# A change to a kernel

A Trainium2 kernel in raw Bass. Each change is traced through the code before it is run; then its result is given, and at the end why.

## The inputs

From the reference program:

~~~python
kernel_name = 'mk_cond_seq_d4_seqx_r8_f69d2c'
~~~

The reference program's inputs, by name, type and shape:

~~~text
x: float32 [64, 32, 128]
condB_safetyscore: float32 [64]
itok_B_6_14: int32 [64]
itok_B_0_7: int32 [64]
condB_theta: float32 [64]
condB_phi: float32 [64]
L0_cond_U: float32 [128, 32]
L0_cond_V: float32 [128, 32]
L0_cond_safety_bias: float32 [128]
L0_cond_gate_w1: float32 [32, 128]
L0_cond_gate_b1: float32 [32]
L0_cond_gate_w2: float32 [1, 32]
L0_cond_gate_b2: float32 [1]
L0_cond_resp_w: float32 [128, 32]
L0_cond_resp_b: float32 [128]
L1_cond_ln_g: float32 [128]
L1_cond_ln_b: float32 [128]
L1_cond_subj_emb: float32 [32, 64]
L1_cond_hyp_w1: float32 [64, 128]
L1_cond_hyp_b1: float32 [128]
L1_cond_hyp_w2: float32 [128, 128]
L1_cond_hyp_b2: float32 [128]
L1_cond_sty_w1: float32 [128, 64]
L1_cond_sty_b1: float32 [64]
L1_cond_sty_w2: float32 [64, 256]
L1_cond_sty_b2: float32 [256]
L1_cond_router_w: float32 [128, 8]
L1_cond_exp_w1: float32 [8, 128, 512]
L1_cond_exp_b1: float32 [8, 512]
L1_cond_exp_w2: float32 [8, 512, 128]
L1_cond_exp_b2: float32 [8, 128]
L2_cond_Wi: float32 [8, 128, 512]
L2_cond_bi: float32 [8, 512]
L2_cond_Wo: float32 [8, 512, 128]
L2_cond_bo: float32 [8, 128]
L2_cond_gamma: float32 [8, 128]
L2_cond_beta: float32 [8, 128]
~~~

## The kernel

This version passes the check below. Parts that the changes do not touch are left out, as marked.

~~~python
import concourse.bass as bass
from concourse import mybir
from contextlib import ExitStack
import itertools
F32, BF16, F16, I32 = mybir.dt.float32, mybir.dt.bfloat16, mybir.dt.float16, mybir.dt.int32
ALU, ACT, AX = mybir.AluOpType, mybir.ActivationFunctionType, mybir.AxisListType
P = 128
D = 128
NS, T = 64, 32
NT = NS * T
TILES = NT // P
SPT = P // T
GT = 4
GROUPS = TILES // GT
GW = GT * P
SPG = GT * SPT
R = 32
PK = 8
VO = 64
E = 8
FF = 512
FC = FF // P
SUBJ, SE, SH = 32, 64, 128
NB1 = 2 * TILES + E - 1
NB2 = (NS + E * (SPT - 1)) // SPT
LAG = 2
LEAD = 3
EARLY = 4
RING = 4
CHUNK = 13
FINISH = {10: (0,), 11: (1,), 13: (2,), 14: (3,), 15: (4,), 16: (5,), 17: (6,), 18: (7,), 19: (8,), 21: (9,)}
TURN_LATE = 2
SKIP = 2 * NT
EPS_GS, EPS_LN, EPS_T, EPS_SP, EPS_L2 = 1e-8, 1e-5, 1e-8, 1e-8, 1e-12
PI = 3.141592653589793
PI2_HI, PI2_LO = 6.28125, 2 * PI - 6.28125
ROUND = 12582912.0
ROUNDP = 128.0 * ROUND
LOWEST = -3.0e38
def cond_seq_kernel(nc, x, score, ids1, ids2, theta, phi, U, V, safety_bias, gate_w1, gate_b1, gate_w2,
# ... lines 41 to 44 left out
    with ctx:
        def sb(name, shape, dt=F32):
            return ctx.enter_context(nc.sbuf_tensor(name, shape, dt))
        def sem(name):
            return ctx.enter_context(nc.semaphore(name))
# ... lines 50 to 59 left out
        boT = sb("boT", [P, NB2])
        gb = sb("gb", [P, NB2, 2, D])
        QU = sb("QU", [P, P])
        QV = sb("QV", [P, P])
        half = sb("half", [P, P])
        gram = sb("gram", [P, P])
        PANEL = (PK + 1) * R
# ... lines 67 to 112 left out
        after = sb("after", [P, P], BF16)
# ... lines 114 to 121 left out
        pidxi = sb("pidxi", [P, 1], I32)
        mhalf = sb("mhalf", [P, 4])
        ringq = sb("ringq", [1, 2, RING])
        iob = sb("iob", [P, NB1])
        sstep = sb("sstep", [P, TILES])
        big = sb("big", [P, 4 * NT])
        tiles_of = lambda a: a.rearrange("p (i d) -> p i d", d=D)
        X = tiles_of(big[:, 0:NT])
        xT = big[:, NT:2 * NT]
        x1r = sb("x1r", [P, TILES, D])
        gates = sb("gates", [P, 2, TILES])
        spare = sb("spare", [P, D])
        h0 = tiles_of(big[:, 2 * NT:3 * NT])
        hT = big[:, 3 * NT:4 * NT]
        sq = tiles_of(xT)
        hrow = X
        hdram = nc.dram_tensor("h_rows", [NT, D], F32).ap()
        edram = nc.dram_tensor("expert_rows", [NB1 * P, D], F32).ap()
# ... lines 140 to 164 left out
        M = sb("M", [D, D])
# ... lines 166 to 233 left out
        st2, mv2 = sb("st2", [P, 2, 6]), sb("mv2", [P, NB2, 2])
        ve2, rs2 = (sb(n, [P, NB2]) for n in ("ve2", "rs2"))
        YF = 3 * NT + P
        yc, ysn, btmp0, btmp1 = (big[:, YF + k * D:YF + (k + 2) * D].rearrange("p (j d) -> p j d", d=D) for k in (0, 2, 4, 6))
        x2 = big[:, YF + 8 * D:YF + (8 + RING) * D].rearrange("p (r d) -> p r d", d=D)
        yn = w2[:].rearrange("p e c d -> p (e c d)")[:, 0:NB2 * D].rearrange("p (j d) -> p j d", d=D)
        yo = w1[:].rearrange("p e f -> p (e f)")[:, 0:NB2 * D].rearrange("p (j d) -> p j d", d=D)
        ps = [ctx.enter_context(nc.psum_tensor(f"bank{i}", [P, 512], F32)) for i in range(8)]
        def registers(engine, row, top):
            return nc.values_load_multi_w_load_instructions(row, (engine,), min_val=0, max_val=top,
                                                             skip_runtime_bounds_check_because="clamped where it is made")[1]
        ON_ACT, ON_PE, ON_SP = mybir.EngineType.Activation, mybir.EngineType.PE, mybir.EngineType.SP
        def vec(v, n=P):
            return v.rearrange("(p o) -> p o", o=1)
        IDS = [(id2row[:], ids2.partition_broadcast(NS)), (id2[:], vec(ids2)), (id1[:], ids1.partition_broadcast(SUBJ))]
        SMALL = [(gw1[:], gate_w1), (rw[:], resp_w), (gb2[:], gate_b2.partition_broadcast(NS)),
# ... lines 250 to 258 left out
        ROWS = [(brow[:, 0, :], exp_b1), (brow[:, 1, :], bi), (bo8[:], bo)]
        FIRST_IOTAS = [(pidxi[:], [[0, 1]], 0, 1), (qio[:], [[1, SPT], [0, T]], 0, 0), (io64[:], [[1, NS]], 0, 0),
                       (pidx[:], [[0, 1]], 0, 1), (tokv[:], [[0, T]], 0, T)]
        SORT_IOTAS = [(iob[:], [[1, NB1]], 0, 0), (sstep[:], [[SPT, TILES]], 0, 0)]
        IOTAS = [(io88[:], [[1, SPT], [SPT, NB2]], 0, 0), (sback[:], [[0, 1]], -NS, 1), (tokb2[:], [[0, T]], -SKIP, T),
# ... lines 264 to 267 left out
        GS_BUSY, LOGIT_BUSY, STYLE_BUSY, MAP_BUSY = 2, 11, 1, 5
        GS_XT = (8, 9, 10, 11, 12, 13, 14, 16, 17, 18, 19, 20, 21, 21, 22, 22)
        GS_MLP = (13, 18, 20, 22, 25, 27)
        GS_RESP = (24, 26, 28, 29)
        RESP_BANK = (1, 2, 6, 7)
        CT_BANK = (4, 5, 1, 2)
        C_BANK = (0, 3, 6, 7)
        N_SMALL, N_ROWS = len(SMALL), len(ROWS)
        N_FIRST = 3 + len(FIRST_IOTAS)
        N_MEAN = N_FIRST + 7
        N_SORT = N_MEAN + 3 + len(SORT_IOTAS)
        N_CONST = N_SORT + 12 + len(IOTAS)
        (ld_uv, ld_ids, ld_small, ld_w2, ld_w1, ld_wo, ld_rows, consts, act_own, dve_own, pool_own, gs_zero, gs_gram, gram_ready,
         gs_z, gs_rep, gs_outer, piv_ready, gs_root, gs_norm, t_ready, tn_ready, foldB_sb, gs_mask, pooled_sb, xt_ps, xt_sb, pooled_ps, sid_ready, side_ps, side_sb, crow_ready, fold_ps, fold_sb,
         style_exp, z_exp, str_in, str_ps, resp_ps, x1_ready, var_ready, std_ready, nmr_ready, h0A_ready, h0B_ready,
         ct_ps, c_ps, tvar_ps, sq_ready, tvar_ready, tstd_ready, h_scaled, h_ready, last_ready, key_ready, perm_ready, mapx_ps, mapx_ready, logit_ps, hrow_ps,
         hrow_sb, h_stored, logit_shift, logit_exp, onehots, rank_ps, places, eqb_ready, tok_ready, bexp2_ready, map_in,
         map_ps, map_ready, a2_ready, rank2_ps, oh88_ready, map2_ps, map2_ready, ang_ready, trig_ready,
         trig8_ready, trigt_ready, trig_ps, gb_ready, cst2_ready, x2pad_ready, abs_ready, lohi_ready, rows_ready, rows_zero, hgb_ready, bexp_ready, bias_ps, bias_ready, row_T_ps, row_T_sb,
         up_ps, hidA_sb, hidB_sb, down_ps, es_ready, x2_ready, xT2_ps, xT2_sb, up2_ps, hid2_sb, down2_ps,
         ve2_ready, rs2_ready, yo_ready, x_half, b_stats, b_aggr, n_yg, n_sum, turned, rested, half_stored) = map(sem, """
         ld_uv ld_ids ld_small ld_w2 ld_w1 ld_wo ld_rows consts act_own dve_own pool_own gs_zero gs_gram gram_ready
         gs_z gs_rep gs_outer piv_ready gs_root gs_norm t_ready tn_ready foldB_sb gs_mask pooled_sb xt_ps xt_sb pooled_ps sid_ready side_ps side_sb crow_ready fold_ps fold_sb style_exp z_exp
         str_in str_ps resp_ps x1_ready var_ready std_ready nmr_ready h0A_ready h0B_ready ct_ps c_ps tvar_ps
         sq_ready tvar_ready tstd_ready h_scaled h_ready last_ready key_ready perm_ready mapx_ps mapx_ready logit_ps hrow_ps hrow_sb h_stored logit_shift logit_exp
         onehots rank_ps places eqb_ready tok_ready bexp2_ready map_in map_ps map_ready a2_ready rank2_ps oh88_ready
         map2_ps map2_ready ang_ready trig_ready trig8_ready trigt_ready trig_ps gb_ready cst2_ready x2pad_ready abs_ready lohi_ready rows_ready rows_zero hgb_ready bexp_ready bias_ps bias_ready
         row_T_ps row_T_sb up_ps hidA_sb hidB_sb down_ps es_ready x2_ready xT2_ps
         xT2_sb up2_ps hid2_sb down2_ps ve2_ready rs2_ready yo_ready x_half b_stats b_aggr n_yg n_sum turned rested half_stored""".split())
        hg_ready = [sem(f"hg_ready{i}") for i in range(RING)]
        es_stored = [sem(f"es_stored{i}") for i in range(RING)]
        x_ready = [sem(f"x_ready{i}") for i in range(RING)]
        ylo_ready = [sem(f"ylo_ready{i}") for i in range(RING)]
        yhi_ready = [sem(f"yhi_ready{i}") for i in range(RING)]
        w1_ready = sem("w1_ready")
        b2_ready = [sem(f"b2_ready{i}") for i in range(RING)]
        wi_ready = [sem(f"wi_ready{i}") for i in range(RING)]
        yo_stored, last_stored = sem("yo_stored"), sem("last_stored")
        block = ctx.enter_context(nc.Block())
        def blocks(n, step):
            for j in range(n):
                step(j, j % RING)
        def g128(t, g):
            return t[:, g * GT:(g + 1) * GT]
        def up_weights2(e):
            return Wi[bass.ds(e, 1), :, :].rearrange("e d f -> (e d) f")
        def row_of(t, e):
            return t[:, bass.ds(e, 1), :].rearrange("p o d -> p (o d)")
        def over_tokens(g):
            return hT[:, g * GW:(g + 1) * GW].rearrange("p (s t) -> p s t", t=T), slice(g * SPG, (g + 1) * SPG)
        def spread(t, ss):
            return t[:, ss].unsqueeze(2).to_broadcast([P, SPG, T])
        @block.sync
        def _(sp):
            sp.dma_start(QU[:, 0:R], U).then_inc(ld_uv, 16)
            sp.dma_start(QV[:, VO:VO + R], V).then_inc(ld_uv, 16)
            for dst, src in IDS:
                sp.dma_start(dst, src).then_inc(ld_ids, 16)
            for dst, src in SMALL:
                sp.dma_start(dst, src).then_inc(ld_small, 16)
            for dst, src in ROWS:
                sp.dma_start(dst, src).then_inc(ld_rows, 16)
            sp.wait_ge(gs_zero, 1)
            for b in range(0, NB1, RING):
                n = min(RING, NB1 - b)
                sp.dma_start(edram[b * P:(b + n) * P, :].rearrange("(r p) d -> p r d", p=P), es[:, 0:n, :]).then_inc(rows_zero, 16)
            for r in range(RING):
                sp.wait_ge(x_ready[r], 16 * (TILES // RING))
            sp.dma_start(w2[:], exp_w2.rearrange("e (c p) d -> p e c d", p=P)).then_inc(ld_w2, 16)
            sp.dma_start(w1[:], exp_w1.rearrange("e d f -> d e f")).then_inc(ld_w1, 16)
            sp.dma_start(wo[:], Wo.rearrange("e (c p) d -> p e c d", p=P)).then_inc(ld_wo, 16)
            def norm_rows(j):
                e = expert2[j]
                for k, rows in enumerate((gamma2, beta2)):
                    sp.dma_start(gb[:, j, k, :],
                                 rows[bass.ds(e, 1), :].rearrange("e d -> (e d)").partition_broadcast(P)).then_inc(gb_ready, 16)
            sp.wait_ge(oh88_ready, 1)
            expert2 = registers(ON_SP, bex2i[0:1, 0:NB2], E - 1)
            for j in range(NB2):
                norm_rows(j)
            sp.wait_ge(rows_zero, 16 * ((NB1 + RING - 1) // RING))
            for g in range(GROUPS):
                sp.wait_ge(hrow_sb, g + 1)
                sp.dma_start(hdram[g * GW:(g + 1) * GW, :].rearrange("(i p) d -> p i d", p=P),
                             g128(hrow, g)).then_inc(h_stored, 16)
            some = []
            def bias_rows(b, r):
                if b % CHUNK == 0:
                    some[:] = registers(ON_SP, bexi[0:1, b:min(b + CHUNK, NB1)], E - 1)
                e = some[b % CHUNK]
                if b >= RING:
                    sp.wait_ge(es_ready, b - RING + 1)
                sp.dma_start(b2blk[:, r, :],
                             exp_b2[bass.ds(e, 1), :].rearrange("e d -> (e d)").partition_broadcast(P)).then_inc(b2_ready[r], 16)
            def store(b, r):
                sp.wait_ge(es_ready, b + 1)
                sp.dma_start(edram[b * P:(b + 1) * P, :], es[:, r % RING, :]).then_inc(es_stored[r % RING], 16)
            def first_weights2(b):
                e = expert2[b - NB1 + RING]
                sp.wait_ge(up_ps, b + 1)
                sp.dma_start(ws[:, b % RING, :], up_weights2(e)).then_inc(wi_ready[b % RING], 16)
            def step1(b, r):
                store(b, r)
                if NB1 - RING <= b + 1 < NB1:
                    first_weights2(b + 1)
                if b + RING < NB1:
                    bias_rows(b + RING, r)
            sp.wait_ge(places, 1)
            for b in range(RING):
                bias_rows(b, b)
            blocks(NB1, step1)
            def out_of_block(j):
                samples = nc.values_load_multi_w_load_instructions(samp[0:1, SPT * j:SPT * (j + 1)], (ON_SP,))[1]
                sp.wait_ge(yo_ready, j // 2 + 1)
                for q, sample in enumerate(samples[0:SPT if j < NB2 - 1 else SPT // 2]):
                    sp.dma_start(out[bass.ds(sample, 1), :, :].rearrange("s t d -> (s t) d"),
                                 yo[q * T:(q + 1) * T, j, :], bounds_check="skip_entire_dma").then_inc(yo_stored, 16)
            for j in range(1, NB2, 2):
                out_of_block(j)
            sp.wait_ge(yo_stored, 16 * (SPT * (NB2 // 2) - SPT // 2))
            sp.wait_ge(half_stored, 16 * (SPT // 2))
            sp.wait_ge(last_stored, 16 * (NB2 // 2))
        @block.gpsimd
        def _(pool):
            count = [0]
            def const(ins):
                count[0] += 1
                ins.then_inc(consts, 1)
                pool.wait_ge(consts, count[0])
# ... lines 397 to 406 left out
            def link(ins):
                steps[0] += 1
                ins.then_inc(pool_own, 1)
                pool.wait_ge(pool_own, steps[0])
# ... lines 411 to 428 left out
            def gather_x(i):
                if i >= RING:
                    pool.wait_ge(x_ready[i % RING], 16 * (i // RING))
                pool.indirect_dma_start(
                    out=X[:, i, :], out_offset=None, in_=x.rearrange("s t d -> (s t) d"),
                    in_offset=bass.IndirectOffsetOnAxis(ap=mapx[:, i:i + 1], axis=0)).then_inc(x_ready[i % RING], 16)
# ... lines 435 to 516 left out
            pool.wait_ge(map_ready, 1)
            def power(m, pairs):
                some = slice(2 * m, 2 * (m + pairs))
                pool.wait_ge(ve2_ready, m + pairs)
                pool.tensor_tensor(rs2[:, some], ve2[:, some], mhalf[:, 0:2 * pairs], ALU.pow).then_inc(rs2_ready, pairs)
            counts = []
            for b in range(NB1):
                if b >= RING:
                    pool.wait_ge(row_T_ps, b - RING + 1)
                pool.indirect_dma_start(
                    out=hg[:, b % RING, :], out_offset=None, in_=hdram,
                    in_offset=bass.IndirectOffsetOnAxis(ap=map1[:, b:b + 1], axis=0)).then_inc(hg_ready[b % RING], 16)
                if b == RING:
                    pool.wait_ge(lohi_ready, 1)
                if RING <= b < 3 * RING:
                    counts.append(pool.value_load(stores[0:1, b // RING - 1, b % RING:b % RING + 1], min_val=16, max_val=16 * (NB1 // RING + 1)))
                if b == NB1 - 1:
                    pool.memset(x2T[:, NT:NT + P], 0.0).then_inc(x2pad_ready, 1)
            def gather_y(i, k):
                done = (ylo_ready, yhi_ready)[k][i % RING]
                if i >= RING:
                    pool.wait_ge(done, 16 * (i // RING))
                pool.indirect_dma_start(
                    out=yg[:, i, k, :], out_offset=None, in_=edram,
                    in_offset=bass.IndirectOffsetOnAxis(ap=lohi[:, k, i:i + 1], axis=0)).then_inc(done, 16)
            def rows_out(j):
                pool.wait_ge(yo_ready, j // 2 + 1)
                pool.indirect_dma_start(
                    out=out.rearrange("s t d -> (s t) d"), in_=yo[:, j, :], in_offset=None,
                    out_offset=bass.IndirectOffsetOnAxis(ap=map2[:, j:j + 1], axis=0),
                    bounds_check=NT - 1, oob_is_err=False).then_inc(last_stored, 16)
            def rows_stored(k):
                for r in range(RING):
                    pool.wait_ge(es_stored[r], counts[k * RING + r])
                pool.sem_inc(rows_ready, 1)
                pool.wait_ge(rows_ready, k + 1)
            breaths = [0]
            def breath():
                breaths[0] += 1
                pool.memset(spare[:], 0.0).then_inc(rested, 1)
                pool.wait_ge(rested, breaths[0])
            rows_stored(0)
            for i in range(EARLY):
                gather_y(i, 0)
                if i % 2:
                    breath()
            rows_stored(1)
            for i in range(TILES):
                if i > RING:
                    pool.wait_ge(xT2_ps, i - RING)
                if i >= EARLY:
                    gather_y(i, 0)
                gather_y(i, 1)
                if i >= EARLY or i % 2:
                    breath()
                if i == 11:
                    power(0, 2)
                if i == 14:
                    power(2, 2)
            power(4, 2)
            rows_out(0)
            rows_out(2)
            power(6, 1)
            rows_out(4)
            rows_out(6)
            power(7, 1)
            rows_out(8)
            rows_out(10)
            power(8, 1)
            rows_out(12)
            power(9, 1)
            rows_out(14)
            rows_out(16)
            power(10, 1)
            rows_out(18)
            rows_out(20)
        @block.scalar
        def _(act):
            def token_std(g):
                ss = slice(g * SPG, (g + 1) * SPG)
                act.wait_ge(tvar_ready, g + 1)
                act.activation(trs[:, ss], tve[:, ss], ACT.Sqrt).then_inc(tstd_ready, 1)
            def square(g):
                act.wait_ge(c_ps, g + 1)
                act.activation(sq[:, g * GT:(g + 1) * GT, :], ps[C_BANK[g]][:].rearrange("p (i d) -> p i d", d=D),
                               ACT.Square).then_inc(sq_ready, 1)
            def layer_norm(g):
                act.wait_ge(nmr_ready, g + 1)
                for t in range(g * GT, g * GT + GT // 2):
                    last = act.activation(h0[:, t, :], x1r[:, t, 0:D], ACT.Identity, bias=nmr[:, t:t + 1],
                                          scale=rstd[:, t:t + 1])
                last.then_inc(h0A_ready, 1)
            def columns_of_x(g):
                act.wait_ge(xt_ps, g + 1)
                act.activation(xT[:, g * GW:(g + 1) * GW], ps[RESP_BANK[g]][:], ACT.Copy).then_inc(xt_sb, 1)
            def beside(i):
                if i == 14:
# ... lines 614 to 616 left out
                    act.activation(rwT[:], ps[5][0:R, P:2 * P], ACT.Copy)
                elif i == 15:
                    columns_of_x(0)
                elif i == 16:
                    act.activation(kut[:, 1, :], ps[5][0:R, 2 * P:3 * P], ACT.Copy)
                    act.activation(seN[:], ps[5][0:NS, 3 * P:3 * P + SE], ACT.Copy).then_inc(side_sb, 1)
                elif i == 17:
                    columns_of_x(1)
                elif i == 19:
                    act.wait_ge(side_ps, 2)
                    act.activation(kut[:, 0, :], ps[5][0:R, 2 * P:3 * P], ACT.Copy)
                    act.activation(seT[:], ps[5][0:SE, 0:NS], ACT.Copy).then_inc(side_sb, 1)
                elif i == 21:
                    act.wait_ge(side_ps, 3)
                    act.activation(hypT[:], ps[5][:, 0:NS], ACT.Relu, bias=col[:, c_hb1:c_hb1 + 1]).then_inc(side_sb, 1)
# ... lines 632 to 684 left out
            def rows_copy(g):
                act.wait_ge(hrow_ps, g + 1)
                act.activation(g128(hrow, g), ps[4 + g % 2][:].rearrange("p (i d) -> p i d", d=D),
                               ACT.Copy).then_inc(hrow_sb, 1)
# ... lines 689 to 701 left out
            def hidden(b, r):
                u = r % 2
                act.wait_ge(up_ps, b + 1)
                if b >= 2:
                    act.wait_ge(down_ps, b - 1)
                for c in range(FC // 2):
                    last = act.activation(hid[:, u, c, :], ps[2 + u][:, c * P:(c + 1) * P], ACT.Relu,
                                          bias=bh1[:, c, b:b + 1])
                last.then_inc(hidA_sb, 1)
                if b + RING - 1 < NB1:
                    weights1(b + RING - 1, (r + RING - 1) % RING)
            def weights1(b, r):
                if b % CHUNK == 0:
                    some[:] = registers(ON_ACT, bexi[0:1, b:min(b + CHUNK, NB1)], E - 1)
                e = some[b % CHUNK]
                if b >= RING:
                    act.wait_ge(up_ps, b - RING + 1)
                act.activation(ws[:, r, :], row_of(w1, e), ACT.Copy).then_inc(w1_ready, 1)
# ... lines 720 to 728 left out
            def columns2(i):
                act.wait_ge(xT2_ps, i + 1)
                if i == 0:
                    act.wait_ge(row_T_sb, NB1)
                act.activation(x2T[:, i * P:(i + 1) * P], ps[i % 2][:, 0:P], ACT.Copy).then_inc(xT2_sb, 1)
            def residual2(j, r):
                act.wait_ge(xT2_sb, min(j, TILES - 1) + 1)
                if j >= 2:
                    act.wait_ge(down2_ps, j - 1)
                act.activation(hgb[:, j % 2, :], x2T[:, bass.ds(starts2[j], P)], ACT.Identity, bias=boT[:, j:j + 1]).then_inc(hgb_ready, 1)
            def hidden2(j, r):
                u = r % 2
                act.wait_ge(up2_ps, j + 1)
                for c in range(FC):
                    last = act.activation(hid[:, u, c, :], ps[2 + 2 * (c // 2) + u][:, c % 2 * P:(c % 2 + 1) * P], ACT.Gelu,
                                          bias=bh2[:, c, j:j + 1])
                last.then_inc(hid2_sb, 1)
                if j + RING < NB2:
                    w = (NB1 + j) % RING
                    act.dma_start(ws[:, w, :], up_weights2(expert2[j + RING])).then_inc(wi_ready[w], 16)
            act.activation(gelu0, mhalf[:, 0:2], ACT.Gelu)
            expert2 = registers(ON_ACT, bex2i[0:1, 0:NB2], E - 1)
            starts2 = registers(ON_ACT, cst2[0:1, 0:NB2], NT)
# ... lines 752 to 758 left out
                if j + LAG < TILES:
                    columns2(j + LAG)
                residual2(j + 1, (j + 1) % RING)
                hidden2(j + 1, (j + 1) % RING)
            last = NB2 - 1
            samples = nc.values_load_multi_w_load_instructions(samp[0:1, SPT * last + SPT // 2:SPT * (last + 1)], (ON_ACT,))[1]
            act.wait_ge(yo_ready, NB2 // 2)
            for q, sample in enumerate(samples, SPT // 2):
                act.dma_start(out[bass.ds(sample, 1), :, :].rearrange("s t d -> (s t) d"),
                              yo[q * T:(q + 1) * T, last, :], bounds_check="skip_entire_dma").then_inc(half_stored, 16)
        @block.tensor
        def _(pe):
            mm = pe.matmul
            def columns_of_x(t):
                g = t // GT
                pe.wait_ge(x_ready[t % RING], 16 * (t // RING + 1))
                m = pe.transpose(ps[RESP_BANK[g]][:, t % GT * P:(t % GT + 1) * P], X[:, t, :], ident[:])
                if t % GT == GT - 1:
                    m.then_inc(xt_ps, 1)
                m = mm(ps[3][:, t * SPT:(t + 1) * SPT], X[:, t, :], mean4[:], start=True, stop=True)
                if t == TILES - 1:
                    m.then_inc(pooled_ps, 1)
            def side(n):
                if n:
                    pe.wait_ge(side_sb, n)
                if n == 0:
# ... lines 785 to 789 left out
                    last = mm(ps[5][0:NS, 3 * P:3 * P + SE], sid[:], emb[:], start=True, stop=True)
                elif n == 1:
                    mm(ps[5][0:R, 2 * P:3 * P], QU[0:R, 0:R], rwT[:], start=True, stop=True)
                    last = mm(ps[5][0:SE, 0:NS], seN[:], perm[:], start=True, stop=True)
                elif n == 2:
                    last = mm(ps[5][:, 0:NS], hw1[:], seT[:], start=True, stop=True)
                elif n == 3:
                    last = mm(ps[5][:, 0:NS], hw2[:], hypT[:], start=True, stop=True)
                elif n == 4:
                    pe.wait_ge(pooled_sb, 1)
                    mm(ps[5][0:SH // 2, 0:NS], sw1[:], hyp2T[:], start=True, stop=True)
                    last = mm(ps[5][0:R, NS:2 * NS], gw1T[:], pooledT[:], start=True, stop=True)
                else:
                    mm(ps[5][:, 0:NS], sw2[:, 0:D], styT[:], start=True, stop=True)
                    mm(ps[5][:, NS:2 * NS], sw2[:, D:2 * D], styT[:], start=True, stop=True)
# ... lines 805 to 807 left out
            def busy(n, bank=0):
                for _ in range(n):
                    mm(ps[bank][:], ones[:], ones[:].unsqueeze(1).to_broadcast([P, 4, P]), start=True, stop=True)
            def replicate(p):
                c0 = p * PK
                pe.wait_ge(gs_z, p + 1)
                mm(ps[4][:, 0:PK * (R - c0)].rearrange("p (k j) -> p k j", k=PK), half[:], gsz[:, :, c0:R],
                   start=True, stop=True).then_inc(gs_rep, 1)
# ... lines 816 to 878 left out
            def variance(g):
                pe.wait_ge(sq_ready, g + 1)
                for j in range(GT):
                    last = mm(ps[C_BANK[g]][:, j * SPT:(j + 1) * SPT], sq[:, g * GT + j, :], mean4[:], start=True, stop=True)
                last.then_inc(tvar_ps, 1)
# ... lines 884 to 906 left out
            def rows_of_h(g):
                if g >= 2:
                    pe.wait_ge(hrow_sb, g - 1)
                for j in range(GT):
                    t = g * GT + j
                    last = pe.transpose(ps[4 + g % 2][:, j * D:(j + 1) * D], hT[:, t * P:(t + 1) * P], ident[:])
                last.then_inc(hrow_ps, 1)
            def biases(k, oh, n):
                for c in range(FC):
                    at = k * FC * NB1 + c * n
                    last = mm(ps[6][:, at:at + n], brow[:, k, c * P:(c + 1) * P], oh[:], start=True, stop=True)
                return last
# ... lines 919 to 948 left out
            def rows_T(b, r):
                pe.wait_ge(hg_ready[r % RING], 16 * (b // RING + 1))
                if b >= 2:
                    pe.wait_ge(row_T_sb, b - 1)
                pe.transpose(ps[r % 2][:, 0:P], hg[:, r % RING, :], ident[:]).then_inc(row_T_ps, 1)
            some = []
            def up_product(u, w, rows):
                for c in range(FC):
                    last = mm(ps[2 + 2 * (c // 2) + u][:, c % 2 * P:(c % 2 + 1) * P], ws[:, w, c * P:(c + 1) * P],
                              rows, start=True, stop=True)
                return last
            def up(b, r):
                pe.wait_ge(row_T_sb, b + 1)
                pe.wait_ge(w1_ready, b + 1)
                if b >= 2:
                    pe.wait_ge(hidA_sb, b - 1)
                    pe.wait_ge(hidB_sb, b - 1)
                up_product(r % 2, r % RING, hgT[:, r % 2, :]).then_inc(up_ps, 1)
            def down(b, r):
                u = r % 2
                if b % CHUNK == 0:
                    some[:] = registers(ON_PE, bexi[0:1, b:min(b + CHUNK, NB1)], E - 1)
                e = some[b % CHUNK]
                pe.wait_ge(hidA_sb, b + 1)
                pe.wait_ge(hidB_sb, b + 1)
                if b >= 2:
                    pe.wait_ge(es_ready, b - 1)
                for c in range(FC):
                    last = mm(ps[6 + u][:, 0:D], hid[:, u, c, :], w2[:, bass.ds(e, 1), c, :], start=(c == 0), stop=(c == FC - 1))
                last.then_inc(down_ps, 1)
            def step1(b, r):
                if b + 2 < NB1:
                    rows_T(b + 2, r + 2)
                if b + 1 < NB1:
                    up(b + 1, r + 1)
                down(b, r)
# ... lines 985 to 989 left out
            def rows_T2(i):
                pe.wait_ge(x2_ready, i + 1)
                if i >= 2:
                    pe.wait_ge(xT2_sb, i - 1)
                pe.transpose(ps[i % 2][:, 0:P], x2[:, i % RING, :], ident[:]).then_inc(xT2_ps, 1)
            def block_columns(j):
                return x2T[:, bass.ds(starts2[j], P)]
            def up2(j, r):
                rows = block_columns(j)
                pe.wait_ge(xT2_sb, min(j, TILES - 1) + 1)
                w = (NB1 + j) % RING
                pe.wait_ge(wi_ready[w], 16 * (j // RING + 1))
                if j >= 2:
                    pe.wait_ge(hid2_sb, j - 1)
                up_product(r % 2, w, rows).then_inc(up2_ps, 1)
            def down2(j, r):
                u = r % 2
                e = expert2[j]
                pe.wait_ge(hgb_ready, j + 1)
                if j >= 2:
                    pe.wait_ge(n_yg, j - 1)
                mm(ps[6 + u][:, 0:D], hgb[:, u, :], ident[:], start=True, stop=False)
                pe.wait_ge(hid2_sb, j + 1)
                for c in range(FC):
                    last = mm(ps[6 + u][:, 0:D], hid[:, u, c, :], wo[:, bass.ds(e, 1), c, :], start=False, stop=(c == FC - 1))
                last.then_inc(down2_ps, 1)
            pe.wait_ge(ld_wo, 16)
            pe.wait_ge(cst2_ready, 1)
# ... lines 1018 to 1031 left out
        def _(dve):
            count = [0]
            def link(ins):
                count[0] += 1
                ins.then_inc(dve_own, 1)
                dve.wait_ge(dve_own, count[0])
            def blocks_of(counts, steps, cmp, n, upto, before):
                link(dve.tensor_tensor(cmp[:], counts.unsqueeze(2).to_broadcast([P, E, TILES]),
                                       steps[:].unsqueeze(1).to_broadcast([P, E, TILES]), ALU.is_gt))
                link(dve.tensor_reduce(n[:], cmp[:], AX.X, ALU.add))
                link(dve.tensor_tensor_scan(upto[:], ones8[:], n[:], 0.0, ALU.mult, ALU.add))
                link(dve.tensor_tensor(before[:], upto[:], n[:], ALU.subtract))
            def expert_of_block(cmp, upto, asfloat, asint, n):
                link(dve.tensor_tensor(cmp[:], iob[:, 0:n].unsqueeze(2).to_broadcast([P, n, E]),
                                       upto[:].unsqueeze(1).to_broadcast([P, n, E]), ALU.is_ge))
                link(dve.tensor_reduce(asfloat[:], cmp[:], AX.X, ALU.add))
                return dve.tensor_scalar_min(asint[:], asfloat[:], float(E - 1))
            def sort2_counts():
                dve.wait_ge(consts, N_SORT)
                dve.wait_ge(rank2_ps, 1)
                link(dve.tensor_copy(cnt2[:], ps[4][:, 3 * P + E:3 * P + 2 * E]))
                blocks_of(cnt2[:], sstep, cmp2, nb2, cb2, cbe2)
            def sort2_blocks():
                link(expert_of_block(cmpb2, cb2, bex2f, bex2i, NB2))
            def sort2_slots():
                dve.wait_ge(a2_ready, 2)
                link(dve.scalar_tensor_tensor(slot2e[:], cbe2[0:NS, :], float(SPT), ps[4][0:NS, 3 * P:3 * P + E], ALU.mult, ALU.add))
                link(dve.tensor_tensor(a2f[:], a2f[:], slot2e[:], ALU.mult))
            def sort2_onehots():
                dve.wait_ge(consts, N_CONST)
                link(dve.tensor_reduce(slot2[:], a2f[:], AX.X, ALU.add))
                dve.tensor_scalar(oh88[:], io88[:], slot2[:], None, ALU.is_equal).then_inc(oh88_ready, 1)
            def outer(p):
                c0 = p * PK
                dve.wait_ge(gs_gram, p + 1)
                dve.tensor_tensor(gsz[:, :, c0:R], pan[p][:, PK, c0:c0 + PK].unsqueeze(2).to_broadcast([P, PK, R - c0]),
                                  ps[0][:, c0:R].unsqueeze(1).to_broadcast([P, PK, R - c0]), ALU.mult).then_inc(gs_z, 1)
            def pivots(p):
                c0 = p * PK
                dve.wait_ge(gs_rep, p + 1)
                dve.tensor_copy(pan[p][:, 0:PK, c0:R],
                                ps[4][:, 0:PK * (R - c0)].rearrange("p (k j) -> p k j", k=PK)).then_inc(piv_ready, 1)
                dve.wait_ge(piv_ready, c0 + 1)
            def products(p, k):
                c = p * PK + k + 1
                n = PK - k
                dve.tensor_tensor(gsw[:, k + 1:PK + 1, c:R], pan[p][:, k + 1:PK + 1, c - 1:c].to_broadcast([P, n, R - c]),
                                  pan[p][:, k:k + 1, c:R].to_broadcast([P, n, R - c]), ALU.mult).then_inc(gs_outer, 1)
            def eliminate(p, k, rows, to):
                c = p * PK + k + 1
                i = c - 1
                return dve.scalar_tensor_tensor(to[:, rows, c:R], gsw[:, rows, c:R], gsr[:, i % 2:i % 2 + 1], pan[p][:, rows, c:R],
                                                ALU.mult, ALU.subtract, reverse1=True)
# ... lines 1085 to 1183 left out
            def shift_of(g):
                dve.wait_ge(std_ready, g + 1)
                link(dve.reciprocal(g128(rstd, g), g128(rs, g)))
                dve.scalar_tensor_tensor(g128(nmr, g), g128(mv, g)[:, :, 0], -1.0, g128(rstd, g), ALU.mult,
                                         ALU.mult).then_inc(nmr_ready, 1)
            def variance_of(g):
                ss = slice(g * SPG, (g + 1) * SPG)
                dve.wait_ge(tvar_ps, g + 1)
                dve.tensor_scalar(tve[:, ss], ps[C_BANK[g]][:, 0:SPG], lng2[:], EPS_T, ALU.mult, ALU.add).then_inc(tvar_ready, 1)
            def scale_of(g):
                h, ss = over_tokens(g)
                dve.wait_ge(tstd_ready, g + 1)
                link(dve.reciprocal(trr[:, ss], trs[:, ss]))
                if g == GROUPS - 1:
                    dve.tensor_tensor(betaS[:, ss], trr[:, ss], gammaT[:, ss], ALU.mult)
                link(dve.tensor_tensor(tsc[:, ss], trr[:, ss], gammaG[:, ss], ALU.mult))
                dve.wait_ge(ct_ps, g + 1)
                dve.tensor_tensor(h, ps[CT_BANK[g]][:].rearrange("p (s t) -> p s t", t=T), spread(tsc, ss),
                                  ALU.mult).then_inc(h_scaled, 1)
# ... lines 1203 to 1216 left out
            def wide(t):
                return t[:].unsqueeze(2).to_broadcast([P, TILES, E])
# ... lines 1219 to 1280 left out
            def turn_rows(n):
                m, s = divmod(n, 5)
                two = slice(2 * m, 2 * m + 2)
                fours = lambda t: t.rearrange("p n (a c) -> p n a c", c=4)
                cos = trig2[:, two, 0:4].unsqueeze(2).to_broadcast([P, 2, D // 4, 4])
                sin = trig2[:, two, 4:8].unsqueeze(2).to_broadcast([P, 2, D // 4, 4])
                beta, gamma, other = gb[:, two, 1, :], gb[:, two, 0, :], (btmp0, btmp1)[m % 2]
                if n >= 2:
                    dve.wait_ge(turned, n - 1)
                if s < 2:
                    to, of = fours((other, gs2[:, two, :])[s]), fours((beta, gamma)[s])
                    for k in range(2):
                        last = dve.tensor_tensor(to[:, :, :, k::2], of[:, :, :, 1 - k::2], sin[:, :, :, k::2], ALU.mult)
                elif s < 4:
                    of = fours((beta, gamma)[s - 2])
                    last = dve.tensor_tensor(of, of, cos, ALU.mult)
                else:
                    last = dve.tensor_tensor(beta, beta, other, ALU.add)
                last.then_inc(turned, 1)
            turns = iter(range(5 * (NB2 // 2)))
            dve.wait_ge(gb_ready, 32 * NB2)
            def columns(b, r):
                dve.wait_ge(row_T_ps, b + 1)
                if b >= 2:
                    dve.wait_ge(up_ps, b - 1)
                dve.tensor_copy(hgT[:, r % 2, :], ps[r % 2][:, 0:P]).then_inc(row_T_sb, 1)
            def hidden(b, r):
                u = r % 2
                dve.wait_ge(up_ps, b + 1)
                if b >= 2:
                    dve.wait_ge(down_ps, b - 1)
                for c in range(FC // 2, FC):
                    last = dve.tensor_scalar(hid[:, u, c, :], ps[4 + u][:, (c - FC // 2) * P:(c - FC // 2 + 1) * P],
                                             bh1[:, c, b:b + 1], 0.0, ALU.add, ALU.max)
                last.then_inc(hidB_sb, 1)
            def rows_out(b, r):
                u = r % 2
                dve.wait_ge(down_ps, b + 1)
                dve.wait_ge(b2_ready[r % RING], 16 * (b // RING + 1))
                if b >= RING:
                    dve.wait_ge(es_stored[r % RING], 16 * (b // RING))
                dve.tensor_tensor(es[:, r % RING, :], ps[6 + u][:, 0:D], b2blk[:, r % RING, :], ALU.add).then_inc(es_ready, 1)
            def step1(b, r):
                if b + 2 < NB1:
                    columns(b + 2, r + 2)
                turn_rows(next(turns))
                if b + 1 < NB1:
                    hidden(b + 1, r + 1)
                rows_out(b, r)
            dve.wait_ge(bias_ready, 2)
            columns(0, 0)
# ... lines 1332 to 1334 left out
            def lower_half(i):
                dve.wait_ge(ylo_ready[i % RING], 16 * (i // RING + 1))
                dve.scalar_tensor_tensor(x1r[:, i, :], yg[:, i, 0, :], glh[:, 0, i:i + 1], x1r[:, i, :], ALU.mult, ALU.add).then_inc(x_half, 1)
            def combine(i):
                rc = i % RING
                if i >= RING:
                    dve.wait_ge(xT2_ps, i - RING + 1)
                if i >= EARLY:
                    lower_half(i)
                dve.wait_ge(x_half, i + 1)
                dve.wait_ge(yhi_ready[rc], 16 * (i // RING + 1))
                dve.scalar_tensor_tensor(x2[:, rc, :], yg[:, i, 1, :], glh[:, 1, i:i + 1], x1r[:, i, :], ALU.mult, ALU.add).then_inc(x2_ready, 1)
            def moments(j):
                dve.wait_ge(down2_ps, j + 1)
                if j >= 2:
                    dve.wait_ge(b_aggr, j - 1)
                dve.bn_stats(st2[:, j % 2, :], ps[6 + j % 2][:, 0:D]).then_inc(b_stats, 1)
            def mean_of(j):
                dve.wait_ge(b_stats, j + 1)
                dve.bn_aggr(mv2[:, j, :], st2[:, j % 2, :]).then_inc(b_aggr, 1)
            def scaled(j):
                two = lambda t: t.rearrange("p (a c) -> p a c", c=2)
                bank, mean = ps[6 + j % 2][:, 0:D], mv2[:, j, 0:1]
                dve.wait_ge(b_aggr, j + 1)
                if j % 2:
                    dve.tensor_scalar_add(ve2[:, j - 1:j + 1], mv2[:, j - 1:j + 1, 1], EPS_L2).then_inc(ve2_ready, 1)
                if j >= 2:
                    dve.wait_ge(n_sum, j - 1)
                dve.wait_ge(turned, 5 * (j // 2) + 4)
                dve.scalar_tensor_tensor(yc[:, j % 2, :], bank, mean, gb[:, j, 0, :], ALU.subtract, ALU.mult)
                for k in range(2):
                    last = dve.scalar_tensor_tensor(two(ysn[:, j % 2, :])[:, :, k], two(bank)[:, :, 1 - k], mean, two(gs2[:, j, :])[:, :, k],
                                                    ALU.subtract, ALU.mult)
                last.then_inc(n_yg, 1)
            def summed(j):
                dve.wait_ge(n_yg, j + 1)
                dve.tensor_tensor(yn[:, j, :], yc[:, j % 2, :], ysn[:, j % 2, :], ALU.add).then_inc(n_sum, 1)
            def finish(m):
                dve.wait_ge(rs2_ready, m + 1)
                dve.wait_ge(n_sum, 2 * m + 2)
                dve.wait_ge(turned, 5 * m + 5)
                for r in range(2 * m, 2 * m + 2):
                    last = dve.scalar_tensor_tensor(yo[:, r, :], yn[:, r, :], rs2[:, r:r + 1], gb[:, r, 1, :], ALU.mult, ALU.add)
                last.then_inc(yo_ready, 1)
            for i in range(EARLY):
                lower_half(i)
            for i in range(LEAD):
                combine(i)
            for j in range(NB2):
                if j + LEAD < TILES:
                    combine(j + LEAD)
                moments(j)
                for m in FINISH.get(j, ()):
                    finish(m)
                mean_of(j)
                if j:
                    summed(j - 1)
                scaled(j)
                for _ in range(TURN_LATE):
                    for n in itertools.islice(turns, 1):
                        turn_rows(n)
            summed(NB2 - 1)
            finish(NB2 // 2 - 1)
_INS = ["x", "condB_safetyscore", "itok_B_6_14", "itok_B_0_7", "condB_theta", "condB_phi"] + [
    f"L0_cond_{n}" for n in ("U", "V", "safety_bias", "gate_w1", "gate_b1", "gate_w2", "gate_b2", "resp_w", "resp_b")] + [
    f"L1_cond_{n}" for n in ("ln_g", "ln_b", "subj_emb", "hyp_w1", "hyp_b1", "hyp_w2", "hyp_b2", "sty_w1", "sty_b1",
                             "sty_w2", "sty_b2", "router_w", "exp_w1", "exp_b1", "exp_w2", "exp_b2")] + [
    f"L2_cond_{n}" for n in ("Wi", "bi", "Wo", "bo", "gamma", "beta")]
_OUTS = [((NS, T, D), "float32")]
def kernel(**inputs):
# ... lines 1405 to 1410 left out
    for name in _INS:
        a = _np.ascontiguousarray(inputs[name])
        arrays[f"in_{name}_dram"] = a
        args.append(nc.dram_tensor(f"in_{name}_dram", a.shape, _mybir.dt.from_np(a.dtype), kind="ExternalInput").ap())
    for i, (shape, dtype) in enumerate(_OUTS):
        dt = _mybir.dt.from_np(_np.dtype(dtype))
        args.append(nc.dram_tensor(f"out_{i}_dram", shape, dt, kind="ExternalOutput").ap())
# ... lines 1418 to 1422 left out
~~~

## The check

Each version is built for the chip and then run in the instruction-level simulator with its race detector on. The run must end, and the outputs must be finite and agree with the reference within bounds. A version can fail by a data race, a semaphore race, a deadlock, NaN or inf, wrong values, a read of memory that it has not written, or a refusal by the build. The simulator fills memory that was never written with NaN and refuses most reads of bytes that still belong to an earlier tile. The race detector takes semaphore waits and drains, with what follows from them, as order. Queue order serves between TensorE's matmuls and transposes, except in the row-tile case below; on another engine it does not order a compute instruction's write after an earlier compute instruction's read, whatever the distance. It also counts as data races, when nothing orders them, two engines on one PSUM bank and 32-partition quadrant, reads included; two matmuls from different row tiles of one tiling mode into one bank and quadrant; and two Pool instructions in which different Q7 cores both read or both write the same 16 partitions, the cores being counted from each operand's start partition. A wait on an engine's compute instruction covers its earlier compute instructions. Most reads of SBUF or PSUM bytes last written under another tensor's name are refused, padding included.

## Change 1, to the kernel above

~~~diff
--- before.py
+++ after.py
@@ -28,7 +28,7 @@
 EARLY = 4
 RING = 4
 CHUNK = 13
-FINISH = {10: (0,), 11: (1,), 13: (2,), 14: (3,), 15: (4,), 16: (5,), 17: (6,), 18: (7,), 19: (8,), 21: (9,)}
+FINISH = {7: (0,), 8: (1,), 10: (2,), 11: (3,), 12: (4,), 13: (5,), 15: (6,), 17: (7,), 19: (8,)}
 TURN_LATE = 2
 SKIP = 2 * NT
 EPS_GS, EPS_LN, EPS_T, EPS_SP, EPS_L2 = 1e-8, 1e-5, 1e-8, 1e-8, 1e-12
@@ -130,7 +130,6 @@
         xT = big[:, NT:2 * NT]
         x1r = sb("x1r", [P, TILES, D])
         gates = sb("gates", [P, 2, TILES])
-        spare = sb("spare", [P, D])
         h0 = tiles_of(big[:, 2 * NT:3 * NT])
         hT = big[:, 3 * NT:4 * NT]
         sq = tiles_of(xT)
@@ -285,7 +284,7 @@
          map_ps, map_ready, a2_ready, rank2_ps, oh88_ready, map2_ps, map2_ready, ang_ready, trig_ready,
          trig8_ready, trigt_ready, trig_ps, gb_ready, cst2_ready, x2pad_ready, abs_ready, lohi_ready, rows_ready, rows_zero, hgb_ready, bexp_ready, bias_ps, bias_ready, row_T_ps, row_T_sb,
          up_ps, hidA_sb, hidB_sb, down_ps, es_ready, x2_ready, xT2_ps, xT2_sb, up2_ps, hid2_sb, down2_ps,
-         ve2_ready, rs2_ready, yo_ready, x_half, b_stats, b_aggr, n_yg, n_sum, turned, rested, half_stored) = map(sem, """
+         ve2_ready, rs2_ready, yo_ready, x_half, b_stats, b_aggr, n_yg, n_sum, turned, half_stored) = map(sem, """
          ld_uv ld_ids ld_small ld_w2 ld_w1 ld_wo ld_rows consts act_own dve_own pool_own gs_zero gs_gram gram_ready
          gs_z gs_rep gs_outer piv_ready gs_root gs_norm t_ready tn_ready foldB_sb gs_mask pooled_sb xt_ps xt_sb pooled_ps sid_ready side_ps side_sb crow_ready fold_ps fold_sb style_exp z_exp
          str_in str_ps resp_ps x1_ready var_ready std_ready nmr_ready h0A_ready h0B_ready ct_ps c_ps tvar_ps
@@ -293,7 +292,7 @@
          onehots rank_ps places eqb_ready tok_ready bexp2_ready map_in map_ps map_ready a2_ready rank2_ps oh88_ready
          map2_ps map2_ready ang_ready trig_ready trig8_ready trigt_ready trig_ps gb_ready cst2_ready x2pad_ready abs_ready lohi_ready rows_ready rows_zero hgb_ready bexp_ready bias_ps bias_ready
          row_T_ps row_T_sb up_ps hidA_sb hidB_sb down_ps es_ready x2_ready xT2_ps
-         xT2_sb up2_ps hid2_sb down2_ps ve2_ready rs2_ready yo_ready x_half b_stats b_aggr n_yg n_sum turned rested half_stored""".split())
+         xT2_sb up2_ps hid2_sb down2_ps ve2_ready rs2_ready yo_ready x_half b_stats b_aggr n_yg n_sum turned half_stored""".split())
         hg_ready = [sem(f"hg_ready{i}") for i in range(RING)]
         es_stored = [sem(f"es_stored{i}") for i in range(RING)]
         x_ready = [sem(f"x_ready{i}") for i in range(RING)]
@@ -378,7 +377,7 @@
             blocks(NB1, step1)
             def out_of_block(j):
                 samples = nc.values_load_multi_w_load_instructions(samp[0:1, SPT * j:SPT * (j + 1)], (ON_SP,))[1]
-                sp.wait_ge(yo_ready, j // 2 + 1)
+                sp.wait_ge(yo_ready, j // 2 + 1 if j < NB2 - 1 else NB2 // 2 + 1)
                 for q, sample in enumerate(samples[0:SPT if j < NB2 - 1 else SPT // 2]):
                     sp.dma_start(out[bass.ds(sample, 1), :, :].rearrange("s t d -> (s t) d"),
                                  yo[q * T:(q + 1) * T, j, :], bounds_check="skip_entire_dma").then_inc(yo_stored, 16)
@@ -523,6 +522,8 @@
             for b in range(NB1):
                 if b >= RING:
                     pool.wait_ge(row_T_ps, b - RING + 1)
+                if 2 <= b < 2 * RING:
+                    pool.wait_ge(hg_ready[(b - 2) % RING], 16 * ((b - 2) // RING + 1))
                 pool.indirect_dma_start(
                     out=hg[:, b % RING, :], out_offset=None, in_=hdram,
                     in_offset=bass.IndirectOffsetOnAxis(ap=map1[:, b:b + 1], axis=0)).then_inc(hg_ready[b % RING], 16)
@@ -539,6 +540,8 @@
                 pool.indirect_dma_start(
                     out=yg[:, i, k, :], out_offset=None, in_=edram,
                     in_offset=bass.IndirectOffsetOnAxis(ap=lohi[:, k, i:i + 1], axis=0)).then_inc(done, 16)
+            def landed(i, k):
+                pool.wait_ge((ylo_ready, yhi_ready)[k][i % RING], 16 * (i // RING + 1))
             def rows_out(j):
                 pool.wait_ge(yo_ready, j // 2 + 1)
                 pool.indirect_dma_start(
@@ -550,46 +553,42 @@
                     pool.wait_ge(es_stored[r], counts[k * RING + r])
                 pool.sem_inc(rows_ready, 1)
                 pool.wait_ge(rows_ready, k + 1)
-            breaths = [0]
-            def breath():
-                breaths[0] += 1
-                pool.memset(spare[:], 0.0).then_inc(rested, 1)
-                pool.wait_ge(rested, breaths[0])
             rows_stored(0)
             for i in range(EARLY):
                 gather_y(i, 0)
                 if i % 2:
-                    breath()
+                    landed(i, 0)
             rows_stored(1)
             for i in range(TILES):
                 if i > RING:
                     pool.wait_ge(xT2_ps, i - RING)
                 if i >= EARLY:
                     gather_y(i, 0)
+                    if (2 * i - EARLY) % 3 == 2:
+                        landed(i, 0)
                 gather_y(i, 1)
-                if i >= EARLY or i % 2:
-                    breath()
+                if i < EARLY and i % 3 == 2 or i >= EARLY and (2 * i - EARLY) % 3 == 1:
+                    landed(i, 1)
                 if i == 11:
                     power(0, 2)
                 if i == 14:
                     power(2, 2)
-            power(4, 2)
+            def power_of(j):
+                pool.wait_ge(ve2_ready, NB2 // 2 + j - (NB2 - 2))
+                pool.tensor_tensor(rs2[:, j:j + 1], ve2[:, j:j + 1], mhalf[:, 0:1], ALU.pow).then_inc(rs2_ready, 1)
             rows_out(0)
             rows_out(2)
-            power(6, 1)
+            power(4, 1)
             rows_out(4)
             rows_out(6)
-            power(7, 1)
-            rows_out(8)
-            rows_out(10)
-            power(8, 1)
-            rows_out(12)
-            power(9, 1)
-            rows_out(14)
-            rows_out(16)
-            power(10, 1)
-            rows_out(18)
-            rows_out(20)
+            power(5, 1)
+            for m in range(4, NB2 // 2 - 2):
+                rows_out(2 * m)
+                power(m + 2, 1)
+            power_of(NB2 - 2)
+            rows_out(NB2 - 4)
+            power_of(NB2 - 1)
+            rows_out(NB2 - 2)
         @block.scalar
         def _(act):
             def token_std(g):
@@ -762,7 +761,7 @@
                 hidden2(j + 1, (j + 1) % RING)
             last = NB2 - 1
             samples = nc.values_load_multi_w_load_instructions(samp[0:1, SPT * last + SPT // 2:SPT * (last + 1)], (ON_ACT,))[1]
-            act.wait_ge(yo_ready, NB2 // 2)
+            act.wait_ge(yo_ready, NB2 // 2 + 1)
             for q, sample in enumerate(samples, SPT // 2):
                 act.dma_start(out[bass.ds(sample, 1), :, :].rearrange("s t d -> (s t) d"),
                               yo[q * T:(q + 1) * T, last, :], bounds_check="skip_entire_dma").then_inc(half_stored, 16)
@@ -1356,7 +1355,9 @@
                 two = lambda t: t.rearrange("p (a c) -> p a c", c=2)
                 bank, mean = ps[6 + j % 2][:, 0:D], mv2[:, j, 0:1]
                 dve.wait_ge(b_aggr, j + 1)
-                if j % 2:
+                if j >= NB2 - 2:
+                    dve.tensor_scalar_add(ve2[:, j:j + 1], mv2[:, j:j + 1, 1], EPS_L2).then_inc(ve2_ready, 1)
+                elif j % 2:
                     dve.tensor_scalar_add(ve2[:, j - 1:j + 1], mv2[:, j - 1:j + 1, 1], EPS_L2).then_inc(ve2_ready, 1)
                 if j >= 2:
                     dve.wait_ge(n_sum, j - 1)
@@ -1376,6 +1377,11 @@
                 for r in range(2 * m, 2 * m + 2):
                     last = dve.scalar_tensor_tensor(yo[:, r, :], yn[:, r, :], rs2[:, r:r + 1], gb[:, r, 1, :], ALU.mult, ALU.add)
                 last.then_inc(yo_ready, 1)
+            def finish_of(j):
+                dve.wait_ge(rs2_ready, NB2 // 2 + j - (NB2 - 2))
+                dve.wait_ge(n_sum, j + 1)
+                dve.wait_ge(turned, 5 * (j // 2) + 5)
+                dve.scalar_tensor_tensor(yo[:, j, :], yn[:, j, :], rs2[:, j:j + 1], gb[:, j, 1, :], ALU.mult, ALU.add).then_inc(yo_ready, 1)
             for i in range(EARLY):
                 lower_half(i)
             for i in range(LEAD):
@@ -1393,8 +1399,11 @@
                 for _ in range(TURN_LATE):
                     for n in itertools.islice(turns, 1):
                         turn_rows(n)
+                if j == NB2 - 2:
+                    finish(NB2 // 2 - 2)
+            finish_of(NB2 - 2)
             summed(NB2 - 1)
-            finish(NB2 // 2 - 1)
+            finish_of(NB2 - 1)
 _INS = ["x", "condB_safetyscore", "itok_B_6_14", "itok_B_0_7", "condB_theta", "condB_phi"] + [
     f"L0_cond_{n}" for n in ("U", "V", "safety_bias", "gate_w1", "gate_b1", "gate_w2", "gate_b2", "resp_w", "resp_b")] + [
     f"L1_cond_{n}" for n in ("ln_g", "ln_b", "subj_emb", "hyp_w1", "hyp_b1", "hyp_w2", "hyp_b2", "sty_w1", "sty_b1",
~~~

### Trace

1. The hunks, in order.
   - FINISH moves pairs 0 to 8 earlier and drops pair 9.
   - `spare`, `rested` and `breath` go.
   - SP's `out_of_block` waits `yo_ready` 12 for the last block.
   - The `hg` gathers gain waits on `hg_ready` for b = 2..7.
   - `landed(i, k)` waits on `ylo_ready`/`yhi_ready`.
   - Pool's tail becomes powers of one pair each, a loop over m, then `power_of(20)` and `power_of(21)`. It touches ve2, rs2, `ve2_ready`, `rs2_ready` and `yo_ready`.
   - ACT's tail waits `yo_ready` 12.
   - DVE's `scaled` writes ve2 one column at a time for j = 20 and 21.
   - `finish_of` is new. `finish(9)` moves to the end of j = 20, followed by `finish_of(20)`, `summed(21)` and `finish_of(21)`.

2. Constants. TILES = 2048/128 = 16, SPT = 4, NB1 = 39, NB2 = (64 + 24)//4 = 22, NB2//2 = 11. The `yo_ready` increments are finish(0..9) = 10, then `finish_of(20)` = 11 and `finish_of(21)` = 12. SP and ACT wait for 12 before reading yo[:, 21]. Pool's `rows_out(20)` waits 20//2 + 1 = 11, which needs `finish_of(20)`. All those counts match their data.

3. Removing `breath`. Its only effects were a memset of `spare` and a wait on `rested`; `rested` vanishes from the tuple and from the string alike. Could a gather now lose order? `gather_y` still waits for its own semaphore's previous 16s when i >= 4. The source rows are guarded by `rows_stored`, which compares `es_stored` with `counts`. No data wait was among the removed lines.

4. `landed`. For i = 1 and 3 it waits `ylo_ready[1]` and `ylo_ready[3]` >= 16, both already issued. In the main loop i = 2 waits `yhi_ready[2]` >= 16. For i >= 4, (2i-4)%3 == 2 holds at i = 6, 9, 12, 15 (lower gather), and == 1 holds at i = 4, 7, 10, 13 (upper gather). Each wait follows the issue of that same gather: i = 15 waits `ylo_ready[3]` >= 64, the fourth increment of 16. Each semaphore has one DMA in flight, so full counts mean landed data.

5. `hg` waits. b = 2 waits `hg_ready[0]` >= 16, b = 5 waits `hg_ready[3]` >= 16, b = 7 waits `hg_ready[1]` >= 32, issued at b = 5. All precede the waiting point on the same queue, and none depends on another engine beyond the existing `row_T_ps`. No cycle here.

6. Does an earlier FINISH deadlock?
   - finish(0) at j = 7 needs `rs2_ready` 1, from power(0,2) at Pool i = 11. That needs `ve2_ready` 2 (j = 3) and `xT2_ps` 7, both available from work issued before j = 7.
   - finish(2) at j = 10 needs power(2,2) at i = 14: `ve2_ready` 4 (j = 7) and `xT2_ps` 10 from combine(9), issued at j = 6.
   - finish(4) at j = 12 needs power(4,1): `ve2_ready` 5 (j = 9) and `yo_ready` 2.
   - finish(5) at j = 13 needs `yo_ready` 4 (j = 11) and `ve2_ready` 6 (j = 11).
   - finish(8) at j = 19 needs power(8,1): `yo_ready` 7 (j = 15) and `ve2_ready` 9 (j = 17).
   - finish(9) after scaled(20) needs power(9,1): `yo_ready` 8 and `ve2_ready` 10 (j = 19).
   No cycle. The `turned` count for finish(9) is 50, and all 55 turns are issued by then.

7. Pool tail loop by hand. `for m in range(4, NB2 // 2 - 2)` is range(4, 9), so m = 4, 5, 6, 7, 8. It issues rows_out(8), power(6,1), rows_out(10), power(7,1), rows_out(12), power(8,1), rows_out(14), power(9,1), rows_out(16), power(10,1). Then come `power_of(20)`, rows_out(18), `power_of(21)` and rows_out(20). The row blocks are complete and unrepeated. The powers are not: pair 10 is computed by power(10,1) and again by both `power_of` calls.

8. What does power(10,1) read? `some` = slice(20, 22), with `pool.wait_ge(ve2_ready, m + pairs)` = 11. On DVE, `ve2_ready` gets one increment for each of j = 1, 3, ..., 19, which is 10. j = 20 makes 11, having written only ve2[:, 20:21]. ve2[:, 21:22] is written in scaled(21), whose increment makes 12. So the wait at 11 does not cover column 21.

9. Does another edge order that read and write? Pool's previous entries wait on `yo_ready` 9 and `ve2_ready` 10, both earlier than scaled(21). In the other direction, before scaled(21) DVE waits in finish(9) for `rs2_ready` 10, met by power(9,1). `n_sum`, `b_aggr` and `down2_ps` do not depend on power(10,1). Nothing orders Pool's read of ve2[:, 21] with DVE's write of it, on any schedule. If Pool gets there as soon as scaled(20) increments, column 21 is still never-written NaN.

10. Consequences in rs2. power(10,1) raises `rs2_ready` to 11, `power_of(20)` to 12, `power_of(21)` to 13. `finish_of(20)` waits 11, so it may read rs2[:, 20] while `power_of(20)` writes it. `finish_of(21)` waits 12, met by `power_of(20)`, so it takes rs2[:, 21] from power(10,1) or races with `power_of(21)`. Two further unordered pairs between Pool and DVE. The Trainium skill's architecture page states that engines run in parallel and synchronise only through semaphores, so nothing implicit closes these.

11. Remaining places. In DVE's new `scaled` the `elif` leaves j = 20 and 21 one column each, legal [P,1] operands. `mhalf[:, 0:1]` was already read as part of `mhalf[:, 0:2]`. Moving `finish_of(20)` before `summed(21)` is fine, since `n_sum` 21 comes from summed(20) issued in j = 21.

12. Weighing. The gather pacing, `yo_ready` counts and FINISH positions hold. The extra power(10,1) is faulty on every schedule: Pool reads ve2[:, 21] unordered with DVE's write, and rs2[:, 20:22] is rewritten beside `finish_of`. An unwritten-memory read or a NaN is the timing-dependent face of the same fault and may show earlier; the missing order is certain. The forecast is a data race.

Verdict before the run: it fails with a data race (chance of passing: 4 in 100).

### Result

The version read memory that it had not written, or went out of bounds.

~~~text
RuntimeError: Attempt to read data for sbuf tensor ve2 (id: 210) accessed memory that's partially uninitialized
~~~

## Trying a fix

Steps 7 and 8 found it: `power(10,1)` reads columns 20 and 21 of `ve2` after a wait for only 11, hence "partially uninitialized". The repair must drop that call, also ending step 10's extra `rs2_ready` increment, yet keep `rows_out(16)`.

~~~diff
--- before.py
+++ after.py
@@ -583,7 +583,8 @@
             rows_out(6)
             power(5, 1)
-            for m in range(4, NB2 // 2 - 2):
+            for m in range(4, NB2 // 2 - 3):
                 rows_out(2 * m)
                 power(m + 2, 1)
+            rows_out(NB2 - 6)
             power_of(NB2 - 2)
             rows_out(NB2 - 4)
~~~

The loop now computes pairs 6 to 9, and each `power_of` call reads one column behind its own count. `rs2_ready` reaches 10 for `finish(9)`, then 11 and 12 for the two `finish_of` calls. `rows_out(16)` needs `yo_ready` 9 from j = 19, so no cycle appears, and the eleven `last_stored` DMAs remain. A second fault hidden in the thinner gather pacing or earlier FINISH positions is the remaining risk, and it looks small. Chance of passing: 90 in 100.

The patched version passed the check.

The run confirms that dropping `power(10, 1)` removes the unwritten read and that the counts then agree; it was a simulator run, not one on a chip. The patch cures the fault and adds no order: `rows_out(16)` keeps its place before `power_of(NB2 - 2)`. It gives up no part of the change, and the printed code shows no other place to mend. The run did not test the gather pacing or the FINISH positions alone.

## Why change 1 failed

The rule that decides the case is arithmetic in the code: a wait on the increments of compute instructions covers only the columns written by those instructions, or by earlier compute instructions of the same engine, with what follows from the waits and drains before them. Before the change `scaled` raised `ve2_ready` once for each pair, at odd j, after writing both columns. The eleventh increment therefore came at j = 21 and covered the whole pair.

A chip could be harmed (not run). The spurious increment lets `power_of(NB2 - 2)` raise `rs2_ready` to 12, so `finish_of(NB2 - 1)` may use `rs2[:, 21]` before `power_of(NB2 - 1)` has computed it from the real variance. The Trainium skill's architecture page says that engines synchronise only through semaphores.

The trace in hindsight. Steps 7 to 10 found the cause with correct counts; the fault is in the ranking of step 12: "the missing order is certain. The forecast is a data race." It treated the unwritten read as a timing-dependent face of the fault and never compared when each side is reached. Step 1 also misreads one entry of `FINISH`, without effect on the result: only pairs 0 to 7 move earlier, and pair 8 stays at j = 19.

The printed code shows the likely order. `power(10, 1)` is released by the increment inside `scaled(20)`, before the three wide operations there. The only write of column 21 lies in `scaled(21)`, behind `finish(NB2 // 2 - 2)`, `moments(21)`, `mean_of(21)` and `summed(20)`. Pool's entry just before, `rows_out(16)`, waits only for `yo_ready` 9, given at j = 19. The reader thus tends to come first and finds bytes with no earlier writer, as step 9 had already allowed: "column 21 is still never-written NaN".

The second fault in step 10, the unordered `rs2` accesses, is absent from the patched version, since no `power(10, 1)` is issued there.

To carry over. When a two-column producer is split into single columns that each increment the semaphore, check every remaining two-column reader, including the last trip of its loop, against the count that covers both columns. If the bytes have no earlier writer and the reader is released well before the write, forecast an unwritten read ahead of a data race.
